# Moving the output stage's prologue into the tail of the attention stage

A Trainium2 kernel in raw Bass, reviewed for correctness before it was run.

## The reference

~~~python
import numpy as np
import jax
import jax.numpy as jnp
def _softmax(x, axis=-1):
    return jax.nn.softmax(x, axis=axis)
def _gelu(x):
    return jax.nn.gelu(x, approximate=True)
def _silu(x):
    return jax.nn.silu(x)
def _sigmoid(x):
    return jax.nn.sigmoid(x)
def _layernorm(x, axis=-1, eps=1e-05):
    m = jnp.mean(x, axis=axis, keepdims=True)
    v = jnp.var(x, axis=axis, keepdims=True)
    return (x - m) / jnp.sqrt(v + eps)
def _scatter_add(tgt, idx, src, axis=0):
    return tgt.at[idx].add(src)
def _segment_sum(src, seg, n):
    return jax.ops.segment_sum(src, seg, n)
kernel_name = 'mk_seq_preln_d1_jaxref_r8_cdaf72'
def setup_inputs(seed: int=0):
    np.random.seed(seed)
    _w = jnp.asarray
    def _L0_attn_setup():
        import jax, jax.numpy as jnp
        import numpy as np
        E = 128
        H = 16
        HD = E // H
        MAX_REL = 20
        key = jax.random.key(seed)
        ks = jax.random.split(key, 12)
        B, S = (4, 128)
        def lin_w(k):
            return jax.random.normal(k, (E, E), dtype=jnp.float32) * (1.0 / np.sqrt(E))
        return {'hidden_states': jax.random.normal(ks[0], (B, S, E), dtype=jnp.float32), 'Wq': lin_w(ks[1]), 'bq': jnp.zeros((E,), jnp.float32), 'Wk': lin_w(ks[2]), 'bk': jnp.zeros((E,), jnp.float32), 'Wv': lin_w(ks[3]), 'bv': jnp.zeros((E,), jnp.float32), 'Wo': lin_w(ks[4]), 'bo': jnp.zeros((E,), jnp.float32), 'rel_k': jax.random.uniform(ks[5], (2 * MAX_REL + 1, HD), jnp.float32, -0.24, 0.24), 'rel_v': jax.random.uniform(ks[6], (2 * MAX_REL + 1, HD), jnp.float32, -0.24, 0.24)}
    _L0_attn_in = _L0_attn_setup()
    def _L0_ffn_setup():
        import jax, jax.numpy as jnp
        import numpy as np
        DIM = 128
        HIDDEN = 384
        SCALE = 1.0 / 127.0
        def _dequant(w_int, dtype):
            return w_int.astype(dtype) * jnp.asarray(SCALE, dtype)
        key = jax.random.key(seed)
        k_x, k_g, k_u, k_d = jax.random.split(key, 4)
        x = jax.random.normal(k_x, (4, 256, DIM), dtype=jnp.float32)
        w_gate = jax.random.randint(k_g, (HIDDEN, DIM), -127, 128, dtype=jnp.int32)
        w_up = jax.random.randint(k_u, (HIDDEN, DIM), -127, 128, dtype=jnp.int32)
        w_down = jax.random.randint(k_d, (DIM, HIDDEN), -127, 128, dtype=jnp.int32)
        return {'x': x, 'w_gate': w_gate, 'w_up': w_up, 'w_down': w_down}
    _L0_ffn_in = _L0_ffn_setup()
    _d = {'L0_attn_hidden_states': _L0_attn_in['hidden_states'], 'L0_attn_Wq': _L0_attn_in['Wq'], 'L0_attn_bq': _L0_attn_in['bq'], 'L0_attn_Wk': _L0_attn_in['Wk'], 'L0_attn_bk': _L0_attn_in['bk'], 'L0_attn_Wv': _L0_attn_in['Wv'], 'L0_attn_bv': _L0_attn_in['bv'], 'L0_attn_Wo': _L0_attn_in['Wo'], 'L0_attn_bo': _L0_attn_in['bo'], 'L0_attn_rel_k': _L0_attn_in['rel_k'], 'L0_attn_rel_v': _L0_attn_in['rel_v'], 'L0_ffn_w_gate': _L0_ffn_in['w_gate'], 'L0_ffn_w_up': _L0_ffn_in['w_up'], 'L0_ffn_w_down': _L0_ffn_in['w_down']}
    _x0 = _d['L0_attn_hidden_states']
    _d['L0_attn_hidden_states'] = jax.random.normal(jax.random.fold_in(jax.random.key(seed), 1), (16, 512, 128), dtype=_x0.dtype)
    del _x0
    return _d
def reference(L0_attn_hidden_states, L0_attn_Wq, L0_attn_bq, L0_attn_Wk, L0_attn_bk, L0_attn_Wv, L0_attn_bv, L0_attn_Wo, L0_attn_bo, L0_attn_rel_k, L0_attn_rel_v, L0_ffn_w_gate, L0_ffn_w_up, L0_ffn_w_down):
    def _L0_attn_ref(hidden_states, Wq, bq, Wk, bk, Wv, bv, Wo, bo, rel_k, rel_v):
        import jax, jax.numpy as jnp
        import numpy as np
        E = 128
        H = 16
        HD = E // H
        MAX_REL = 20
        B, S, _ = hidden_states.shape
        scale = jnp.sqrt(jnp.float32(HD))
        def proj(W, b):
            return (hidden_states @ W.T + b).reshape(B, S, H, HD).transpose(0, 2, 1, 3)
        q = proj(Wq, bq)
        k = proj(Wk, bk)
        v = proj(Wv, bv)
        pos = jnp.arange(S)
        idx = jnp.clip(pos[None, :] - pos[:, None], -MAX_REL, MAX_REL) + MAX_REL
        rk2 = rel_k[idx]
        rv2 = rel_v[idx]
        attn1 = jnp.einsum('bhqd,bhkd->bhqk', q, k)
        attn2 = jnp.einsum('bhqd,qkd->bhqk', q, rk2)
        attn = jax.nn.softmax((attn1 + attn2) / scale, axis=-1)
        w1 = jnp.einsum('bhqk,bhkd->bhqd', attn, v)
        w2 = jnp.einsum('bhqk,qkd->bhqd', attn, rv2)
        x = (w1 + w2).transpose(0, 2, 1, 3).reshape(B, S, E)
        out = x @ Wo.T + bo
        return out
    def _L0_ffn_ref(x, w_gate, w_up, w_down):
        import jax, jax.numpy as jnp
        import numpy as np
        DIM = 128
        HIDDEN = 384
        SCALE = 1.0 / 127.0
        def _dequant(w_int, dtype):
            return w_int.astype(dtype) * jnp.asarray(SCALE, dtype)
        wg = _dequant(w_gate, x.dtype)
        wu = _dequant(w_up, x.dtype)
        wd = _dequant(w_down, x.dtype)
        gate = jnp.einsum('bsd,hd->bsh', x, wg)
        up = jnp.einsum('bsd,hd->bsh', x, wu)
        h = jax.nn.silu(gate) * up
        return jnp.einsum('bsh,dh->bsd', h, wd)
    x = L0_attn_hidden_states
    x = x + _L0_attn_ref(_layernorm(x, axis=-1), L0_attn_Wq, L0_attn_bq, L0_attn_Wk, L0_attn_bk, L0_attn_Wv, L0_attn_bv, L0_attn_Wo, L0_attn_bo, L0_attn_rel_k, L0_attn_rel_v)
    x = x + _L0_ffn_ref(_layernorm(x, axis=-1), L0_ffn_w_gate, L0_ffn_w_up, L0_ffn_w_down)
    return x
_drawn_inputs = setup_inputs
def setup_inputs(seed=0):
    import zlib
    import numpy as np
    out = dict(_drawn_inputs(seed))
    spreads = {'L0_attn_bq': (0.0, 0.53),
     'L0_attn_bk': (0.0, 0.8),
     'L0_attn_bv': (0.0, 0.1),
     'L0_attn_bo': (0.0, 0.1)}
    factors = {'L0_attn_rel_k': 2.784}
    for name, (base, spread) in spreads.items():
        noise = np.random.default_rng([zlib.crc32(name.encode()), seed]).standard_normal(out[name].shape)
        drawn = base * np.exp(spread * noise) if base else spread * noise
        out[name] = jnp.asarray(drawn.astype(out[name].dtype))
    for name, factor in factors.items():
        out[name] = (out[name] * factor).astype(out[name].dtype)
    return out
~~~

## The kernel before

This version passed the check below.

Parts that the change does not touch are left out, as marked.

~~~python
from contextlib import ExitStack
import numpy as np
import concourse.bass as bass
from concourse import mybir
F32 = mybir.dt.float32
BF16 = mybir.dt.bfloat16
I32 = mybir.dt.int32
ALU = mybir.AluOpType
ACT = mybir.ActivationFunctionType
AX_X, AX_XY = mybir.AxisListType.X, mybir.AxisListType.XY
ONES_BF16 = float(np.array([0x3F803F80], np.uint32).view(np.float32)[0])
P = 128
B, S, E = 16, 512, 128
H, HD = 16, 8
REL = 20
NREL = 2 * REL + 1
T = S // P
U = B * T
F = 384
FC = F // P
EPS = 1e-5
NOUT = 2 + 2
SLOTS = 6
K_SLOT = {0: (0, 3, 5), 1: (1, 4), 2: (2,)}
K_LOAD = ((0, 0, 3), (3, 0, 2), (5, 0, 1))
Q_LOAD = ((0, 0, 3), (3, 1, 2), (5, 2, 1))
NLOAD = 2 * (len(K_LOAD) + len(Q_LOAD))
PARTS = 3
OPR = SLOTS * HD
HALF = 64
HP = P // HALF
HH = H // HP
GROW = OPR
DROW = GROW + 3
ROWS = DROW + 3
HG = 8
NG = H // HG
SUB = T * NG
NBANK = 3
QB = 2
QROW = 64
QROWS = QROW * (QB - 1) + OPR
WB = 4
WR = P // (WB * HD)
CW = -(-REL // WB) * WB
# ... lines 46 to 48 left out
ZLO_W = ZLO_0
ZHI_0 = P - QB
ZHI_W = ZHI_0 + REL + P
EXT_0 = 176
EXT = 2 * EXT_0 + 1
VW = 2 * T * H * V16
VGW = VW + 2 * T * H
# ... lines 56 to 77 left out
class Memory:
    def __init__(self, nc, ctx):
        self.nc, self.ctx = nc, ctx
    def sb(self, name, shape, dt=F32):
        return self.ctx.enter_context(self.nc.sbuf_tensor(name, shape, dt))
    def ps(self, name, shape, dt=F32):
        return self.ctx.enter_context(self.nc.psum_tensor(name, shape, dt))
    def sem(self, name):
        return self.ctx.enter_context(self.nc.semaphore(name))
# ... lines 87 to 153 left out
def inverse_deviation(nc, pool, k, tmp, at, s_var, s_eps, s_rstd):
# ... lines 155 to 157 left out
    nc.gpsimd.tensor_tensor(tmp["rstd"][:, :], tmp["std"][:, :], k["root"][:, 0:1].to_broadcast([P, T]), ALU.pow).then_inc(s_rstd, 1)
def layernorm_rows(nc, x, xn, tmp):
    for t in range(T):
        ins = nc.vector.tensor_scalar(xn[:, t, :], x[:, t, :], tmp["mv"][:, t, 0:1], tmp["rstd"][:, t:t + 1],
                                      ALU.subtract, ALU.mult)
    return ins
def load_score_operands(sp, k, d, batch, p, pieces=range(NLOAD)):
    jobs = [(name, hp, slot, part, n) for hp in range(HP) for name, table in (("kop", K_LOAD), ("qop", Q_LOAD))
            for slot, part, n in table]
    for name, hp, slot, part, n in [jobs[j] for j in pieces]:
# ... lines 168 to 171 left out
        sp.dma_start(rows, src).then_inc(k["kq_in"][p], 16)
def load_values(sp, k, d, batch, p):
    sp.dma_start(k["vr"][p][:, :], d["v"][bass.ds(batch, 1)].rearrange("o p c -> (o p) c")).then_inc(k["v_in"][p], 16)
    sp.dma_start(k["vg"][p][:, VW:], d["guard"][bass.ds(batch, 1)].rearrange("o p c -> (o p) c")).then_inc(k["v_in"][p], 16)
def stage_project(nc, m, k, d):
    X, x_in = k["x"], k["x_in"]
    xn = m.sb("a_xn", [P, T, E])
    xnT = m.sb("a_xnT", [P, S])
    QF = [m.sb(f"a_qf{p}", [P, S]) for p in range(2)]
    PB = [m.sb(f"a_parts{p}", [P, 2, PARTS, S], BF16) for p in range(2)]
    GD = [m.sb(f"a_gd{p}", [P, VGW - VW]) for p in range(2)]
    VR = [m.sb(f"a_vr{p}", [P, S]) for p in range(2)]
# ... lines 184 to 189 left out
    PR = [m.ps(f"a_pr{p}", [P, 2, S]) for p in range(2)]
# ... lines 191 to 210 left out
    BYTE = float(np.float32(1.0 / 127.0))
    def at0(c):
        return At(0, c, 2, B)
    with nc.Block() as block:
        @block.sync
        def _(sp):
# ... lines 217 to 220 left out
            for n, (dst, src) in enumerate(late):
                sp.dma_start(dst, src).then_inc(s["late"], 16)
                if n == 9:
                    sp.wait_ge(s["xn"], 1)
                    load_x(at0(2))
            def step(at):
                p = at.c % 2
                if at.plus(3).exists():
                    sp.wait_ge(s["xn"], at.count(1, 2))
                    load_x(at.plus(3))
                v, guard = (d[n][bass.ds(at.count(), 1)].rearrange("o p t -> p (o t)") for n in ("v", "guard"))
# ... lines 232 to 248 left out
        def _(pe):
            def transposes(at):
                pe.wait_ge(s["xn"], at.count(1, 1))
                if at.since(1):
                    pe.wait_ge(s["xTs"], at.count())
                for t in range(T):
                    ins = nc.tensor.transpose(pT[:, t * P:(t + 1) * P], xn[:, t, :], k["ident"][:, :])
                ins.then_inc(s["xT"], 1)
            def project(at, n):
                if n == 0:
                    pe.wait_ge(s["xTs"], at.count(1, 1))
                    if at.since(1):
                        pe.wait_ge(s["devac"], at.count())
                if n == 1 and at.since(1):
                    pe.wait_ge(s["ksplit"], at.count())
                if n < 2:
                    nc.tensor.matmul((pq, pk)[n][:, :], k[("wq", "wk")[n]][:, :], xnT[:, :],
                                     start=True, stop=True).then_inc(s["proj"], 1)
                    return
                if at.since(1):
# ... lines 269 to 286 left out
            def subtract_k_part(at, part):
                pe.wait_ge(s[("kevac", "kpart")[part]], at.count(1, 1))
                nc.tensor.matmul(pk[:, :], k["minus"][:, :], PB[at.c % 2][:, 1, part, :],
                                 start=False, stop=True, skip_group_check=True).then_inc(s["kless"], 1)
            transposes(at0(0))
            for n in range(3):
# ... lines 293 to 313 left out
        @block.scalar
        def _(act):
            def rows(at):
                act.wait_ge(s["xT"], at.count(1, 1))
                if at.since(1):
                    act.wait_ge(s["proj"], at.count(3))
                nc.scalar.copy(xnT[:, :], pT[:, :]).then_inc(s["xTs"], 1)
            def part(at, n, part, bank):
                bias = k[("bq", "bk0")[n]][:, 0:1]
                return nc.scalar.activation(PB[at.c % 2][:, n, part, :], bank[:, :], ACT.Identity, bias=bias)
            def projected(at):
                act.wait_ge(s["proj"], at.count(3, 1))
                if at.since(2):
                    act.wait_ge(out[at.c % 2], at.even(1) * (16 * NOUT))
                part(at, 0, 0, pq)
                nc.scalar.activation(QF[at.c % 2][:, :], pq[:, :], ACT.Identity, bias=k["bq"][:, 0:1]).then_inc(s["qevac"], 1)
                act.wait_ge(s["proj"], at.count(3, 2))
                part(at, 1, 0, pk).then_inc(s["kevac"], 1)
                act.wait_ge(s["proj"], at.count(3, 3))
                nc.scalar.copy(VR[at.c % 2][:, :], pv[:, :]).then_inc(s["vevac"], 1)
                act.wait_ge(s["kless"], at.count(2, 1))
                part(at, 1, 1, pk).then_inc(s["kpart"], 1)
            def normalised(at):
                act.wait_ge(s["shift"], at.count(1, 1))
                if at.since(1):
                    act.wait_ge(s["xT"], at.count())
                for t in range(T):
                    ins = nc.scalar.activation(xn[:, t, :], X[at.c % 2][:, t, :], ACT.Identity,
                                               bias=tmp["shift"][:, t:t + 1], scale=tmp["rstd"][:, t:t + 1])
                ins.then_inc(s["xn"], 1)
            normalised(at0(0))
            rows(at0(0))
            normalised(at0(1))
            projected(at0(0))
            def step(at):
                if at.plus(1).exists():
                    rows(at.plus(1))
                act.wait_ge(s["kless"], at.count(2, 2))
                part(at, 1, 2, pk).then_inc(s["ksplit"], 1)
                if at.plus(2).exists():
# ... lines 354 to 356 left out
                if at.count() == 4:
                    act.wait_ge(s["late"], 16 * len(late))
                    nc.scalar.activation(k["wg"][:, :], wgi[:, :], ACT.Copy, scale=BYTE)
                if at.count() == 5:
# ... lines 361 to 365 left out
        def _(pool):
            def deviation(at):
                if at.since(1):
                    pool.wait_ge(s["xn"], at.count())
                pool.wait_ge(s["var"], at.count(1, 1))
                nc.gpsimd.tensor_tensor(tmp["less"][:, :], tmp["mv"][:, :, 0], k["neg"][:, 0:1].to_broadcast([P, T]), ALU.mult)
                inverse_deviation(nc, pool, k, tmp, at, s["var"], s["eps"], s["rstd"])
                pool.wait_ge(s["rstd"], at.count(1, 1))
                nc.gpsimd.tensor_tensor(tmp["shift"][:, :], tmp["less"][:, :], tmp["rstd"][:, :], ALU.mult).then_inc(s["shift"], 1)
            for b in range(3):
                deviation(at0(b))
# ... lines 377 to 397 left out
        def _(dve):
# ... lines 399 to 435 left out
            def statistics(at):
                p = at.c % 2
                def link(ins):
                    ins.then_inc(s["stats"], 1)
                    dve.wait_ge(s["stats"], at.count(1, 1))
# ... lines 441 to 470 left out
def stage_attend(nc, m, k, d):
    K, Q, VG = k["k"], k["q"], k["vg"]
    QD = k["qd"]
    PR = [m.sb(f"b_p{p}", [P, T, H, P]) for p in range(2)]
    WM = m.sb("b_wm", [P, P // (WR * WB), H, WB])
    VR = k["vr"]
    XT = m.sb("b_xt", [P, NQ4 * P])
    XN = [m.sb(f"b_xn{p}", [P, E]) for p in range(2)]
    RD = m.sb("b_rd", [P, H])
    MX = [m.sb(f"b_mx{p}", [P, H]) for p in range(2)]
    nm, r1 = (m.sb(f"b_{n}", [P, H]) for n in ("nm", "r1"))
    NP = m.sb("b_np", [P, HP, 6, HH], BF16)
    MT = m.sb("b_mt", [6 * H, P], BF16)
    DB = [m.sb(f"b_db{p}", [P, 3, T * H], BF16) for p in range(2)]
    DR = m.sb("b_dr", [P, T * H])
    idb = m.sb("b_idb", [P, P], BF16)
    SC = [m.ps(f"b_s{n}", [P, S]) for n in range(NBANK)]
    PA = [m.ps(f"b_a{n}", [P, S]) for n in range(NBANK)]
    PV = m.ps("b_pv", [P, NQ4 * P])
    MI = m.ps("b_mi", [P, S])
    names = ("init", "a_ready", "a_used", "half", "s_ready", "p_ready", "w_ready", "w_masked", "pv_ready", "xt_ready", "rd",
             "mp_ready", "mt_ready", "mt_copied", "xtt_ready", "norm", "m_in",
             "qd_ready", "v_ready", "guard", "ends")
    s = {n: m.sem("b_s_" + n) for n in names}
    xo_out = k["xo_out"]
    kq_in, v_in = k["kq_in"], k["v_in"]
    NKQ = NLOAD
    NGD = 3
    NEND = 3
    NSR = 2 * SUB
    NQD = HP * QB
    SCALE = float(1.0 / np.sqrt(np.float32(HD)))
    PER = 2 * T
    LEAD = 2
    UB = 2 * SUB
    def at0(c):
        return At(0, c, PER, U)
    EARLY = HH // 2
# ... lines 509 to 535 left out
    with nc.Block() as block:
        @block.sync
        def _(sp):
            def guard_rows(at):
                sp.wait_ge(s["mt_copied"], at.count(1, 1))
                p, i = (at.c // T) % 2, at.c % T
                for hp in range(HP):
                    sp.dma_start(Q[p][HALF * hp + GROW:HALF * hp + ROWS, :, hp, i * P:(i + 1) * P],
                                 MT[hp * 6 * HH:(hp + 1) * 6 * HH, :]).then_inc(s["m_in"], 16)
            def operands(at, pieces):
                b = at.c // T + 1
# ... lines 547 to 552 left out
            def unit(at):
# ... lines 554 to 564 left out
                if ahead:
                    for c in range(3, (SUB, NLOAD - SUB)[i]):
                        chunk(c)
                        operands(first, range(c + SUB * i, c + SUB * i + 1))
                if i == 2 and at.since(T) and at.plus(T).exists():
                    load_values(sp, k, d, at.it * 2 + at.c // T + 1, (at.c // T + 1) % 2)
                if at.count() == 4 * T:
                    for p in range(2):
                        sp.wait_ge(xo_out[p], 16 * T)
                if at.since(2):
                    sp.wait_ge(s["norm"], at.count(1, -1))
                    sp.dma_start(d["xo"][bass.ds(at.count(1, -2), 1)].rearrange("o p c -> (o p) c"), XN[at.c % 2][:, :])\
                        .then_inc(xo_out[at.c % 2], 16)
            run_all(unit, PER, U)
            for p in range(2):
                load_rows(sp, k, d, p, p)
            for u in (U - 2, U - 1):
                sp.wait_ge(s["norm"], u + 1)
                sp.dma_start(d["xo"][u], XN[u % 2][:, :]).then_inc(xo_out[u % 2], 16)
        @block.gpsimd
        def _(pool):
            def end_parts(at):
                p = (at.c // T) % 2
                batch = at.it * 2 + at.c // T
                pd = VG[p][:, VW + T * H:VW + 2 * T * H]
                one = k["one"][:, 0:1].to_broadcast([P, T * H])
                pool.wait_ge(v_in[p], (at.even(T) + 1) * 32)
                nc.gpsimd.tensor_tensor(DB[p][:, 0, :], pd, one, ALU.mult).then_inc(s["ends"], 1)
                pool.wait_ge(s["ends"], batch * NEND + 1)
                nc.gpsimd.tensor_tensor(DR[:, :], pd, DB[p][:, 0, :], ALU.subtract)
                nc.gpsimd.tensor_tensor(DB[p][:, 1, :], pd, DB[p][:, 0, :], ALU.subtract).then_inc(s["ends"], 1)
                pool.wait_ge(s["ends"], batch * NEND + 2)
                nc.gpsimd.tensor_tensor(DB[p][:, 2, :], DR[:, :], DB[p][:, 1, :], ALU.subtract).then_inc(s["ends"], 1)
            def guard_parts(at):
                p, i = (at.c // T) % 2, at.c % T
                if i == 0:
                    end_parts(at)
                def link(n, ins):
                    ins.then_inc(s["guard"], 1)
                    pool.wait_ge(s["guard"], at.count(NGD, n))
                pool.wait_ge(s["a_used"], HP * (place[at.count(), HH - 1] + 1))
                if i == 0:
                    pool.wait_ge(s["ends"], (at.it * 2 + at.c // T + 1) * NEND)
# ... lines 608 to 619 left out
            def query_blocks(at):
# ... lines 621 to 629 left out
                for hp in range(HP):
                    one = bc(k["one"][HALF * hp:HALF * hp + OPR, 0:1].to_broadcast([OPR, HH]), 2, P // QB)
                    for j in range(QB):
                        src = Q[p][HALF * hp:HALF * hp + OPR, :, hp, i * P + j:(i + 1) * P:QB]
                        dst = QD[at.c % 2][QROW * j:QROW * j + OPR, :, :].rearrange("p (hh hp) t -> p hp hh t", hp=HP)[:, hp, :, j:P:QB]
                        nc.gpsimd.tensor_tensor(dst, src, one, ALU.mult).then_inc(s["qd_ready"], 1)
                        pool.wait_ge(s["qd_ready"], at.count(NQD, hp * QB + j + 1))
            def values(at):
# ... lines 638 to 645 left out
            guard_parts(at0(0))
            def unit(at):
                if at.since(1):
                    query_blocks(at)
                if at.c % T == 0:
                    values(at)
                if at.plus(1).exists():
                    guard_parts(at.plus(1))
            run_all(unit, PER, U)
        @block.tensor
        def _(pe):
            def row_pair(v, hh):
                p, i, n = (v.c // T) % 2, v.c % T, HP * place[v.count(), hh]
                if i == 0 and hh == 0:
                    pe.wait_ge(kq_in[p], (v.even(T) + 1) * (16 * NKQ))
                if n + HP > NBANK:
                    pe.wait_ge(s["a_used"], n + HP - NBANK)
                for hp in range(HP):
                    r = slice(HALF * hp, HALF * hp + OPR)
                    nc.tensor.matmul(PA[(n + hp) % NBANK][:, :], Q[p][r, hh, hp, i * P:(i + 1) * P], K[p][r, hh, :],
                                     start=True, stop=True).then_inc(s["a_ready"], 1)
            def row_pairs_ahead(at, c):
                for u, hh in pairs_beside(at, c):
# ... lines 669 to 707 left out
            def scores(at, c):
# ... lines 709 to 722 left out
                if not window(t, i):
                    row_pairs_ahead(at, c)
                    both_halves(at, c, (0, 1), True).then_inc(s["s_ready"], 2)
                    return
                both_halves(at, c, (0, 1), True).then_inc(s["half"], 1)
                row_pairs_ahead(at, c)
                pe.wait_ge(s["half"], halves_done(at, c))
# ... lines 730 to 765 left out
                ins.then_inc(s["pv_ready"], 1)
            def guard_transpose(at):
                pe.wait_ge(s["mp_ready"], at.count(1, 1))
                nc.tensor.transpose(MIB, NP[:, :, :, :].rearrange("p hp c hh -> p (hp c hh)"), idb[:, :]).then_inc(s["mt_ready"], 1)
            def output_transposes(at):
                pe.wait_ge(s["xt_ready"], at.count(1, 1))
                for g in range(NQ4):
                    ins = nc.tensor.transpose(MI[:, g * P:(g + 1) * P], XT[:, g * P:(g + 1) * P], k["ident"][:, :])
                ins.then_inc(s["xtt_ready"], 1)
            MIB = MI[0:6 * H, 0:P // 2].bitcast(BF16)
            for n, (u, hh) in enumerate(order[:HH + EARLY]):
                row_pair(at0(u), hh)
                if n == HH + 1:
                    pe.wait_ge(s["init"], 1)
                    guard_transpose(at0(0))
            def unit(at):
                before = at.plus(-1)
                for c in range(SUB):
                    scores(at, c)
# ... lines 785 to 800 left out
                        if at.plus(1).exists():
                            pe.wait_ge(s["mt_copied"], at.count(1, 2))
                        output_transposes(before)
                    if c == 4:
                        value_products(at, 0)
                    if c in (5, 6):
                        value_products(at, 1, range(H // NQ4)[2 * (c - 5):2 * (c - 4)])
                    if c == 7:
                        value_products(at, 2)
            run_all(unit, PER, U)
            end = at0(U - 1)
            value_products(end, T - 1)
            pe.wait_ge(s["norm"], U - 1)
            relative_values(end)
            relative_value_sums(end)
            output_transposes(end)
        @block.scalar
        def _(act):
            def exponentials(at, c):
                t, g, i = c // NG, c % NG, at.c % T
                if c == 0 and at.since(2):
                    act.wait_ge(s["w_ready"], at.count(1, -1))
                for n in range(2):
                    act.wait_ge(s["s_ready"], at.count(NSR, 2 * c + n + 1))
                    src = SC[bank_of(at, 2 * c + n)][:, :]
                    if t == i:
# ... lines 827 to 836 left out
            def guard_copy(at):
                act.wait_ge(s["mt_ready"], at.count(1, 1))
                if at.since(1):
                    act.wait_ge(s["m_in"], at.count(32))
                nc.scalar.copy(MT[:, :], MI[0:6 * H, 0:P // 2].bitcast(BF16)).then_inc(s["mt_copied"], 1)
            def output_copy(at):
                act.wait_ge(s["pv_ready"], at.count(1, 1))
                if at.since(1):
                    act.wait_ge(s["xtt_ready"], at.count(1))
                nc.scalar.copy(XT[:, :], PV[:, :]).then_inc(s["xt_ready"], 1)
            guard_copy(at0(0))
            def unit(at):
                for c in range(SUB):
                    exponentials(at, c)
                    if c == 2 and at.plus(-1).exists():
                        output_copy(at.plus(-1))
                    if c == (2 if at.since(1) else 5) and at.plus(1).exists():
                        guard_copy(at.plus(1))
            run_all(unit, PER, U)
            output_copy(at0(U - 1))
        @block.vector
        def _(dve):
            nc.vector.memset(PV[:, :], 0.0)
            nc.vector.tensor_copy(idb[:, :], k["ident"][:, :]).then_inc(s["init"], 1)
            def row_max(v, hh):
                n = HP * place[v.count(), hh]
                for hp in range(HP):
# ... lines 864 to 867 left out
                    nc.vector.tensor_reduce(MX[v.c % 2][:, h:h + 1], PA[(n + hp) % NBANK][:, :], AX_X, ALU.max,
                                            negate=True).then_inc(s["a_used"], 1)
            def keep_values(at):
                dve.wait_ge(s["w_ready"], at.count(1, 1))
                if at.since(1):
                    dve.wait_ge(s["pv_ready"], at.count(1))
                nc.vector.tensor_tensor(WM[:, :, :, :].rearrange("p g h q -> p (g h) q"),
                                        MI[:, :].rearrange("p (n q) -> p n q", q=WB),
                                        bc(k["wmask"][:, :], 1, S // WB), ALU.mult).then_inc(s["w_masked"], 1)
            def normalise(at):
                dve.wait_ge(s["xtt_ready"], at.count(1, 1))
                v = MI[:, :].rearrange("p (n c) -> p n c", c=32)
                nc.vector.reciprocal(RD[:, :], v[:, :, HD]).then_inc(s["rd"], 1)
                dve.wait_ge(s["rd"], at.count(1, 1))
                if at.since(2):
                    dve.wait_ge(xo_out[at.c % 2], at.even(1) * 16)
                xn = XN[at.c % 2][:, :].rearrange("p (a g d) -> p g a d", a=NQ4, d=HD)
                nc.vector.tensor_tensor(xn, MI[:, :].rearrange("p (g a c) -> p g a c", g=NQ4, a=NQ4)[:, :, :, 0:HD],
                                        bc(RD[:, :].rearrange("p (g a) -> p g a", g=NQ4), 3, HD), ALU.mult).then_inc(s["norm"], 1)
            for u, hh in order[:HH + EARLY]:
                row_max(at0(u), hh)
            def unit(at):
                before = at.plus(-1)
                for c in range(SUB):
                    for u, hh in pairs_beside(at, c):
                        row_max(at.plus(u - at.count()), hh)
                    if before.exists():
                        if c == 1:
                            keep_values(before)
                        if c == 3:
                            normalise(before)
            run_all(unit, PER, U)
            end = at0(U - 1)
            keep_values(end)
            normalise(end)
def load_rows(sp, k, d, batch, p):
    sp.dma_start(k["xa"][p][:, :, :], d["xo"][bass.ds(batch * T, T)].rearrange("t p e -> p t e")).then_inc(k["rows_in"][p], 16)
    sp.dma_start(k["x"][p][:, :, :], d["x"][bass.ds(batch, 1)].rearrange("o (t p) e -> p (o t) e", p=P)).then_inc(k["rows_in"][p], 16)
def stage_output(nc, m, k, d):
    XA, X, x_in = k["xa"], k["x"], k["rows_in"]
    X1 = [m.sb(f"c_x1{p}", [P, T, E]) for p in range(2)]
    XNT = [m.sb(f"c_xnT{p}", [P, S]) for p in range(2)]
    xn, fin, aT = m.sb("c_xn", [P, T, E]), m.sb("c_fin", [P, T, E]), m.sb("c_aT", [P, S])
    sg, hh = m.sb("c_sg", [P, FC, S]), m.sb("c_hh", [P, FC, S])
    tmp = {"st": m.sb("c_st", [P, T, 6]), "mv": m.sb("c_mv", [P, T, 2]), "std": m.sb("c_std", [P, T]),
           "rstd": m.sb("c_rstd", [P, T]), "gap": m.sb("c_gap", [P, 1])}
    pA, pT, py, po = (m.ps(f"c_p{n}", [P, S]) for n in ("a", "t", "y", "o"))
    PG, PU = ([m.ps(f"c_p{n}{p}", [P, S]) for p in range(2)] for n in "gu")
    names = ("xb", "aT", "aTs", "y", "x1", "var", "eps", "rstd", "xn", "xT", "xTs", "gate", "up", "silu", "hid",
             "down", "fin", "out", "dv")
    s = {n: m.sem("c_s_" + n) for n in names}
    def at0(c):
        return At(0, c, 2, B)
    with nc.Block() as block:
        @block.sync
        def _(sp):
            def step(at):
                if at.plus(2).exists():
                    sp.wait_ge(s["x1"], at.count(1, 1))
                    if at.count() == 0:
                        for p in range(2):
                            sp.wait_ge(k["xo_out"][p], 16 * U // 2)
                    load_rows(sp, k, d, at.count() + 2, at.c % 2)
                sp.wait_ge(s["fin"], at.count(1, 1))
                sp.dma_start(d["out"][bass.ds(at.count(), 1)].rearrange("o (t p) e -> p (o t) e", p=P), fin[:, :, :]).then_inc(s["out"], 16)
            run_all(step, 2, B)
            sp.wait_ge(s["out"], 16 * B)
        @block.gpsimd
        def _(pool):
            def biased(at):
                x = X[at.c % 2]
                pool.wait_ge(x_in[at.c % 2], at.even(1) * 32 + 32)
                nc.gpsimd.tensor_tensor(x[:, :, :], x[:, :, :], bc(k["bo"][:, :], 1, T), ALU.add).then_inc(s["xb"], 1)
            def deviation(at):
                inverse_deviation(nc, pool, k, tmp, at, s["var"], s["eps"], s["rstd"])
            biased(at0(0))
            deviation(at0(0))
            biased(at0(1))
            def step(at):
                if at.plus(1).exists():
                    deviation(at.plus(1))
                if at.plus(2).exists():
                    biased(at.plus(2))
            run_all(step, 2, B)
        @block.tensor
        def _(pe):
            def attention_transposes(at):
                pe.wait_ge(x_in[at.c % 2], at.even(1) * 32 + 32)
                if at.since(1):
                    pe.wait_ge(s["aTs"], at.count())
                for t in range(T):
                    ins = nc.tensor.transpose(pA[:, t * P:(t + 1) * P], XA[at.c % 2][:, t, :], k["ident"][:, :])
                ins.then_inc(s["aT"], 1)
            def output_projection(at):
                pe.wait_ge(s["aTs"], at.count(1, 1))
                if at.since(1):
                    pe.wait_ge(s["x1"], at.count())
                for t in range(T):
                    ins = nc.tensor.matmul(py[:, t * P:(t + 1) * P], aT[:, t * P:(t + 1) * P], k["wo"][:, :], start=True, stop=True)
                ins.then_inc(s["y"], 1)
            def row_transposes(at):
                pe.wait_ge(s["xn"], at.count(1, 1))
                if at.since(1):
                    pe.wait_ge(s["xTs"], at.count())
                for t in range(T):
                    ins = nc.tensor.transpose(pT[:, t * P:(t + 1) * P], xn[:, t, :], k["ident"][:, :])
                ins.then_inc(s["xT"], 1)
            def gate_and_up(at, c):
                n = (at.c * FC + c) % 2
                if c == 0:
                    pe.wait_ge(s["xTs"], at.count(1, 1))
                if c >= 2 or at.since(1):
                    pe.wait_ge(s["hid"], at.count(FC, c - 1))
                nc.tensor.matmul(PG[n][:, :], k["wg"][:, c * P:(c + 1) * P], XNT[at.c % 2][:, :], start=True, stop=True).then_inc(s["gate"], 1)
                nc.tensor.matmul(PU[n][:, :], k["wu"][:, c * P:(c + 1) * P], XNT[at.c % 2][:, :], start=True, stop=True).then_inc(s["up"], 1)
            def down(at, c):
                pe.wait_ge(s["hid"], at.count(FC, c + 1))
                if c == 0 and at.since(1):
                    pe.wait_ge(s["fin"], at.count())
                for t in range(T):
                    ins = nc.tensor.matmul(po[:, t * P:(t + 1) * P], hh[:, c, t * P:(t + 1) * P], k["wd"][:, c, :],
                                           start=c == 0 and t == 0, stop=c == FC - 1, skip_group_check=True)
                if c == FC - 1:
                    ins.then_inc(s["down"], 1)
            attention_transposes(at0(0))
            output_projection(at0(0))
            attention_transposes(at0(1))
            row_transposes(at0(0))
            def step(at):
                after = at.plus(1)
                if after.exists():
                    output_projection(after)
                for c in range(FC):
                    gate_and_up(at, c)
                if at.plus(2).exists():
                    attention_transposes(at.plus(2))
                for c in range(FC):
# ... lines 1005 to 1009 left out
        def _(act):
            def transposed_attention(at):
                act.wait_ge(s["aT"], at.count(1, 1))
                if at.since(1):
                    act.wait_ge(s["y"], at.count())
                nc.scalar.copy(aT[:, :], pA[:, :]).then_inc(s["aTs"], 1)
            def transposed_rows(at):
                act.wait_ge(s["xT"], at.count(1, 1))
                nc.scalar.copy(XNT[at.c % 2][:, :], pT[:, :]).then_inc(s["xTs"], 1)
            transposed_attention(at0(0))
            transposed_attention(at0(1))
            transposed_rows(at0(0))
            def step(at):
                for c in range(FC):
                    act.wait_ge(s["gate"], at.count(FC, c + 1))
                    if at.since(1):
                        act.wait_ge(s["hid"], at.count(FC, c - FC + 1))
                    nc.scalar.activation(sg[:, c, :], PG[(at.c * FC + c) % 2][:, :], ACT.Silu).then_inc(s["silu"], 1)
                if at.plus(2).exists():
                    transposed_attention(at.plus(2))
                if at.plus(1).exists():
# ... lines 1031 to 1033 left out
        def _(dve):
            def residual(at):
                p = at.c % 2
                if at.since(2):
                    dve.wait_ge(s["fin"], at.count(1, -1))
                dve.wait_ge(s["y"], at.count(1, 1))
                dve.wait_ge(s["xb"], at.count(1, 1))
                nc.vector.tensor_tensor(X1[p][:, :, :], py[:, :].rearrange("p (t e) -> p t e", t=T), X[p][:, :, :], ALU.add).then_inc(s["x1"], 1)
                dve.wait_ge(s["x1"], at.count(1, 1))
                def link(ins):
                    ins.then_inc(s["dv"], 1)
                    dve.wait_ge(s["dv"], at.count(1, 1))
                layernorm_statistics(nc, X1[p], tmp, link, s["var"])
            def normalise(at):
                dve.wait_ge(s["rstd"], at.count(1, 1))
                if at.since(1):
                    dve.wait_ge(s["xT"], at.count())
                layernorm_rows(nc, X1[at.c % 2], xn, tmp).then_inc(s["xn"], 1)
            def hidden(at, c):
                dve.wait_ge(s["silu"], at.count(FC, c + 1))
                dve.wait_ge(s["up"], at.count(FC, c + 1))
                if at.since(1):
                    dve.wait_ge(s["down"], at.count())
                nc.vector.tensor_tensor(hh[:, c, :], sg[:, c, :], PU[(at.c * FC + c) % 2][:, :], ALU.mult).then_inc(s["hid"], 1)
            residual(at0(0))
            normalise(at0(0))
            def step(at):
                after = at.plus(1)
                if after.exists():
                    residual(after)
                hidden(at, 0)
                hidden(at, 1)
                if after.exists():
                    normalise(after)
                hidden(at, 2)
                dve.wait_ge(s["down"], at.count(1, 1))
                if at.since(1):
                    dve.wait_ge(s["out"], at.count(16))
                nc.vector.tensor_tensor(fin[:, :, :], po[:, :].rearrange("p (t e) -> p t e", t=T), X1[at.c % 2][:, :, :],
                                        ALU.add).then_inc(s["fin"], 1)
            run_all(step, 2, B)
def program(nc, d):
    for name, shape, dt in (("qop", (B, PARTS, P, S), BF16), ("kop", (B, PARTS, P, S), BF16),
                            ("v", (B, P, S), F32), ("guard", (B, P, VGW - VW), F32), ("xo", (U, P, E), F32)):
        d[name] = nc.dram_tensor("scratch_" + name, shape, dt, kind="Internal").ap()
    with ExitStack() as keep:
        m = Memory(nc, keep)
        k = {"ident": m.sb("ident", [P, P]), "wmask": m.sb("wmask", [P, WB]),
             "red": m.sb("red", [P, WR, V16]), "z": m.sb("z", [P, ZLO_W + ZHI_W], BF16),
             "tvd": m.sb("tvd", [P, P * HD]), "tvm": m.sb("tvm", [P, CW * HD]), "tvp": m.sb("tvp", [P, CW * HD]),
             "wq": m.sb("wq", [P, P]), "wk": m.sb("wk", [P, P]), "wv": m.sb("wv", [P, P]), "wo": m.sb("wo", [P, P]),
             "bq": m.sb("bq", [P, 1]), "bk0": m.sb("bk0", [P, 1]), "relend": m.sb("relend", [P, H]),
             "bv2": m.sb("bv2", [P, 2, P]), "bo": m.sb("bo", [P, P]), "relbd": m.sb("relbd", [P, 2, H * REL], BF16),
             "wg": m.sb("wg", [P, F]), "wu": m.sb("wu", [P, F]), "wd": m.sb("wd", [P, FC, P]),
             "x": [m.sb(f"x{p}", [P, T, E]) for p in range(2)], "x_in": [m.sem(f"x_in{p}") for p in range(2)],
             "xa": [m.sb(f"xa{p}", [P, T, E]) for p in range(2)], "rows_in": [m.sem(f"rows_in{p}") for p in range(2)],
             "eps": m.sb("eps", [P, 1]), "root": m.sb("root", [P, 1]), "neg": m.sb("neg", [P, 1]), "one": m.sb("one", [P, 1]),
             "minus": m.sb("minus", [P, P], BF16),
             "stored": [m.sem(f"stored{p}") for p in range(2)], "xo_out": [m.sem(f"xo_out{p}") for p in range(2)],
             "kq_in": [m.sem(f"kq_in{p}") for p in range(2)], "v_in": [m.sem(f"v_in{p}") for p in range(2)],
             "vr": [m.sb(f"vr{p}", [P, S]) for p in range(2)],
             "k": [m.sb(f"k{p}", [P, HH, S], BF16) for p in range(2)],
             "q": [m.sb(f"q{p}", [P, HH, HP, S], BF16) for p in range(2)],
             "qd": [m.sb(f"qd{p}", [P, H, P], BF16) for p in range(2)],
             "vg": [m.sb(f"vg{p}", [P, VGW]) for p in range(2)]}
        for stage in (setup_constants, stage_project, stage_attend, stage_output):
            with ExitStack() as ctx:
                stage(nc, Memory(nc, ctx), k, d)
def kernel(**inputs):
# ... lines 1103 to 1109 left out
    arrays = {
# ... lines 1111 to 1115 left out
        "rkj": np.tile(rel_k[[0, NREL - 1]].T, (SLOTS, 1)),
# ... lines 1117 to 1122 left out
    d = {n[3:]: nc.dram_tensor(n, v.shape, mybir.dt.from_np(v.dtype), kind="ExternalInput").ap() for n, v in arrays.items()}
    d["out"] = nc.dram_tensor("out", (B, S, E), F32, kind="ExternalOutput").ap()
# ... lines 1125 to 1128 left out
~~~

## The change

The change starts the output stage early. Attention rows and residual inputs of the first two batches are loaded in mid-attention. Batch 0's transposes, output projection, residual and layernorm, plus batch 1's transposes, run beside the last two attention units in the three row-max PSUM banks, which are idle by then. The output stage's semaphores and the `x1`, `xnT` and `aT` buffers move to program scope, so its loop continues from the counts already reached. A dummy Silu on ScalarE warms the activation table before the stage begins.

~~~diff
--- before.py
+++ after.py
@@ -492,8 +492,14 @@
              "mp_ready", "mt_ready", "mt_copied", "xtt_ready", "norm", "m_in",
              "qd_ready", "v_ready", "guard", "ends")
     s = {n: m.sem("b_s_" + n) for n in names}
     xo_out = k["xo_out"]
+    o, XA, X, rows_in = k["out"], k["xa"], k["x"], k["rows_in"]
+    X1, XNT, aT = k["x1"][0], k["xnT"][0], k["aT"]
+    XL = m.sb("b_xl", [P, T, E])
+    warm = m.sb("b_warm", [P, 1])
+    tmp = {"st": m.sb("b_st", [P, T, 6]), "mv": m.sb("b_mv", [P, T, 2]), "std": m.sb("b_std", [P, T]),
+           "rstd": m.sb("b_rstd", [P, T]), "gap": m.sb("b_gap", [P, 1])}
     kq_in, v_in = k["kq_in"], k["v_in"]
     NKQ = NLOAD
     NGD = 3
     NEND = 3
@@ -570,15 +576,17 @@
                     load_values(sp, k, d, at.it * 2 + at.c // T + 1, (at.c // T + 1) % 2)
                 if at.count() == 4 * T:
                     for p in range(2):
                         sp.wait_ge(xo_out[p], 16 * T)
+                if i == 3 and at.c // T in (8, 9):
+                    load_attention(sp, k, d, at.c // T - 8, at.c // T - 8)
+                if i == 3 and at.c // T in (10, 11):
+                    load_input(sp, k, d, at.c // T - 10, at.c // T - 10)
                 if at.since(2):
                     sp.wait_ge(s["norm"], at.count(1, -1))
                     sp.dma_start(d["xo"][bass.ds(at.count(1, -2), 1)].rearrange("o p c -> (o p) c"), XN[at.c % 2][:, :])\
                         .then_inc(xo_out[at.c % 2], 16)
             run_all(unit, PER, U)
-            for p in range(2):
-                load_rows(sp, k, d, p, p)
             for u in (U - 2, U - 1):
                 sp.wait_ge(s["norm"], u + 1)
                 sp.dma_start(d["xo"][u], XN[u % 2][:, :]).then_inc(xo_out[u % 2], 16)
         @block.gpsimd
@@ -651,8 +659,12 @@
                     values(at)
                 if at.plus(1).exists():
                     guard_parts(at.plus(1))
             run_all(unit, PER, U)
+            for p in range(2):
+                pool.wait_ge(rows_in[p], 32)
+                nc.gpsimd.tensor_tensor(X[p][:, :, :], X[p][:, :, :], bc(k["bo"][:, :], 1, T), ALU.add).then_inc(o["xb"], 1)
+            inverse_deviation(nc, pool, k, tmp, at0(0), o["var"], o["eps"], o["rstd"])
         @block.tensor
         def _(pe):
             def row_pair(v, hh):
                 p, i, n = (v.c // T) % 2, v.c % T, HP * place[v.count(), hh]
@@ -771,8 +783,27 @@
                 pe.wait_ge(s["xt_ready"], at.count(1, 1))
                 for g in range(NQ4):
                     ins = nc.tensor.transpose(MI[:, g * P:(g + 1) * P], XT[:, g * P:(g + 1) * P], k["ident"][:, :])
                 ins.then_inc(s["xtt_ready"], 1)
+            def first_attention_transposes(p):
+                pe.wait_ge(rows_in[p], 32)
+                if p == 0:
+                    pe.wait_ge(s["a_used"], HP * HH * U)
+                else:
+                    pe.wait_ge(o["aTs"], 1)
+                for t in range(T):
+                    ins = nc.tensor.transpose(PA[0][:, t * P:(t + 1) * P], XA[p][:, t, :], k["ident"][:, :])
+                ins.then_inc(o["aT"], 1)
+            def first_projection():
+                pe.wait_ge(o["aTs"], 1)
+                for t in range(T):
+                    ins = nc.tensor.matmul(PA[1][:, t * P:(t + 1) * P], aT[:, t * P:(t + 1) * P], k["wo"][:, :], start=True, stop=True)
+                ins.then_inc(o["y"], 1)
+            def first_row_transposes():
+                pe.wait_ge(o["xn"], 1)
+                for t in range(T):
+                    ins = nc.tensor.transpose(PA[2][:, t * P:(t + 1) * P], XL[:, t, :], k["ident"][:, :])
+                ins.then_inc(o["xT"], 1)
             MIB = MI[0:6 * H, 0:P // 2].bitcast(BF16)
             for n, (u, hh) in enumerate(order[:HH + EARLY]):
                 row_pair(at0(u), hh)
                 if n == HH + 1:
@@ -806,8 +837,16 @@
                     if c in (5, 6):
                         value_products(at, 1, range(H // NQ4)[2 * (c - 5):2 * (c - 4)])
                     if c == 7:
                         value_products(at, 2)
+                    if at.count() == U - 2 and c == 7:
+                        first_attention_transposes(0)
+                    if at.count() == U - 1:
+                        if c == 1:
+                            first_projection()
+                            first_attention_transposes(1)
+                        if c == 5:
+                            first_row_transposes()
             run_all(unit, PER, U)
             end = at0(U - 1)
             value_products(end, T - 1)
             pe.wait_ge(s["norm"], U - 1)
@@ -843,12 +882,26 @@
                 act.wait_ge(s["pv_ready"], at.count(1, 1))
                 if at.since(1):
                     act.wait_ge(s["xtt_ready"], at.count(1))
                 nc.scalar.copy(XT[:, :], PV[:, :]).then_inc(s["xt_ready"], 1)
+            def first_attention(p):
+                act.wait_ge(o["aT"], p + 1)
+                if p == 1:
+                    act.wait_ge(o["y"], 1)
+                nc.scalar.copy(aT[:, :], PA[0][:, :]).then_inc(o["aTs"], 1)
+            def first_rows():
+                act.wait_ge(o["xT"], 1)
+                nc.scalar.copy(XNT[:, :], PA[2][:, :]).then_inc(o["xTs"], 1)
             guard_copy(at0(0))
             def unit(at):
                 for c in range(SUB):
                     exponentials(at, c)
+                    if at.count() == U - 1:
+                        if c in (0, 3):
+                            first_attention(c // 3)
+                        if c == 7:
+                            first_rows()
+                            nc.scalar.activation(warm[:, :], k["one"][:, :], ACT.Silu)
                     if c == 2 and at.plus(-1).exists():
                         output_copy(at.plus(-1))
                     if c == (2 if at.since(1) else 5) and at.plus(1).exists():
                         guard_copy(at.plus(1))
@@ -883,8 +936,20 @@
                     dve.wait_ge(xo_out[at.c % 2], at.even(1) * 16)
                 xn = XN[at.c % 2][:, :].rearrange("p (a g d) -> p g a d", a=NQ4, d=HD)
                 nc.vector.tensor_tensor(xn, MI[:, :].rearrange("p (g a c) -> p g a c", g=NQ4, a=NQ4)[:, :, :, 0:HD],
                                         bc(RD[:, :].rearrange("p (g a) -> p g a", g=NQ4), 3, HD), ALU.mult).then_inc(s["norm"], 1)
+            def first_residual():
+                dve.wait_ge(o["y"], 1)
+                dve.wait_ge(o["xb"], 1)
+                nc.vector.tensor_tensor(X1[:, :, :], PA[1][:, :].rearrange("p (t e) -> p t e", t=T), X[0][:, :, :], ALU.add).then_inc(o["x1"], 1)
+                dve.wait_ge(o["x1"], 1)
+                def link(ins):
+                    ins.then_inc(o["dv"], 1)
+                    dve.wait_ge(o["dv"], 1)
+                layernorm_statistics(nc, X1, tmp, link, o["var"])
+            def first_normalise():
+                dve.wait_ge(o["rstd"], 1)
+                layernorm_rows(nc, X1, XL, tmp).then_inc(o["xn"], 1)
             for u, hh in order[:HH + EARLY]:
                 row_max(at0(u), hh)
             def unit(at):
                 before = at.plus(-1)
@@ -895,28 +960,32 @@
                         if c == 1:
                             keep_values(before)
                         if c == 3:
                             normalise(before)
+                    if at.count() == U - 1 and c == 1:
+                        first_residual()
+                    if at.count() == U - 1 and c == 3:
+                        first_normalise()
             run_all(unit, PER, U)
             end = at0(U - 1)
             keep_values(end)
             normalise(end)
-def load_rows(sp, k, d, batch, p):
+OUT_SIGNALS = ("xb", "aT", "aTs", "y", "x1", "var", "eps", "rstd", "xn", "xT", "xTs", "gate", "up", "silu", "hid",
+               "down", "fin", "out", "dv")
+def load_attention(sp, k, d, batch, p):
     sp.dma_start(k["xa"][p][:, :, :], d["xo"][bass.ds(batch * T, T)].rearrange("t p e -> p t e")).then_inc(k["rows_in"][p], 16)
+def load_input(sp, k, d, batch, p):
     sp.dma_start(k["x"][p][:, :, :], d["x"][bass.ds(batch, 1)].rearrange("o (t p) e -> p (o t) e", p=P)).then_inc(k["rows_in"][p], 16)
 def stage_output(nc, m, k, d):
     XA, X, x_in = k["xa"], k["x"], k["rows_in"]
-    X1 = [m.sb(f"c_x1{p}", [P, T, E]) for p in range(2)]
-    XNT = [m.sb(f"c_xnT{p}", [P, S]) for p in range(2)]
-    xn, fin, aT = m.sb("c_xn", [P, T, E]), m.sb("c_fin", [P, T, E]), m.sb("c_aT", [P, S])
+    X1, XNT, aT = k["x1"], k["xnT"], k["aT"]
+    xn, fin = m.sb("c_xn", [P, T, E]), m.sb("c_fin", [P, T, E])
     sg, hh = m.sb("c_sg", [P, FC, S]), m.sb("c_hh", [P, FC, S])
     tmp = {"st": m.sb("c_st", [P, T, 6]), "mv": m.sb("c_mv", [P, T, 2]), "std": m.sb("c_std", [P, T]),
            "rstd": m.sb("c_rstd", [P, T]), "gap": m.sb("c_gap", [P, 1])}
     pA, pT, py, po = (m.ps(f"c_p{n}", [P, S]) for n in ("a", "t", "y", "o"))
     PG, PU = ([m.ps(f"c_p{n}{p}", [P, S]) for p in range(2)] for n in "gu")
-    names = ("xb", "aT", "aTs", "y", "x1", "var", "eps", "rstd", "xn", "xT", "xTs", "gate", "up", "silu", "hid",
-             "down", "fin", "out", "dv")
-    s = {n: m.sem("c_s_" + n) for n in names}
+    s = k["out"]
     def at0(c):
         return At(0, c, 2, B)
     with nc.Block() as block:
         @block.sync
@@ -926,9 +995,10 @@
                     sp.wait_ge(s["x1"], at.count(1, 1))
                     if at.count() == 0:
                         for p in range(2):
                             sp.wait_ge(k["xo_out"][p], 16 * U // 2)
-                    load_rows(sp, k, d, at.count() + 2, at.c % 2)
+                    load_attention(sp, k, d, at.count() + 2, at.c % 2)
+                    load_input(sp, k, d, at.count() + 2, at.c % 2)
                 sp.wait_ge(s["fin"], at.count(1, 1))
                 sp.dma_start(d["out"][bass.ds(at.count(), 1)].rearrange("o (t p) e -> p (o t) e", p=P), fin[:, :, :]).then_inc(s["out"], 16)
             run_all(step, 2, B)
             sp.wait_ge(s["out"], 16 * B)
@@ -939,11 +1009,8 @@
                 pool.wait_ge(x_in[at.c % 2], at.even(1) * 32 + 32)
                 nc.gpsimd.tensor_tensor(x[:, :, :], x[:, :, :], bc(k["bo"][:, :], 1, T), ALU.add).then_inc(s["xb"], 1)
             def deviation(at):
                 inverse_deviation(nc, pool, k, tmp, at, s["var"], s["eps"], s["rstd"])
-            biased(at0(0))
-            deviation(at0(0))
-            biased(at0(1))
             def step(at):
                 if at.plus(1).exists():
                     deviation(at.plus(1))
                 if at.plus(2).exists():
@@ -988,12 +1055,8 @@
                     ins = nc.tensor.matmul(po[:, t * P:(t + 1) * P], hh[:, c, t * P:(t + 1) * P], k["wd"][:, c, :],
                                            start=c == 0 and t == 0, stop=c == FC - 1, skip_group_check=True)
                 if c == FC - 1:
                     ins.then_inc(s["down"], 1)
-            attention_transposes(at0(0))
-            output_projection(at0(0))
-            attention_transposes(at0(1))
-            row_transposes(at0(0))
             def step(at):
                 after = at.plus(1)
                 if after.exists():
                     output_projection(after)
@@ -1015,11 +1078,8 @@
                 nc.scalar.copy(aT[:, :], pA[:, :]).then_inc(s["aTs"], 1)
             def transposed_rows(at):
                 act.wait_ge(s["xT"], at.count(1, 1))
                 nc.scalar.copy(XNT[at.c % 2][:, :], pT[:, :]).then_inc(s["xTs"], 1)
-            transposed_attention(at0(0))
-            transposed_attention(at0(1))
-            transposed_rows(at0(0))
             def step(at):
                 for c in range(FC):
                     act.wait_ge(s["gate"], at.count(FC, c + 1))
                     if at.since(1):
@@ -1054,10 +1114,8 @@
                 dve.wait_ge(s["up"], at.count(FC, c + 1))
                 if at.since(1):
                     dve.wait_ge(s["down"], at.count())
                 nc.vector.tensor_tensor(hh[:, c, :], sg[:, c, :], PU[(at.c * FC + c) % 2][:, :], ALU.mult).then_inc(s["hid"], 1)
-            residual(at0(0))
-            normalise(at0(0))
             def step(at):
                 after = at.plus(1)
                 if after.exists():
                     residual(after)
@@ -1086,8 +1144,10 @@
              "bv2": m.sb("bv2", [P, 2, P]), "bo": m.sb("bo", [P, P]), "relbd": m.sb("relbd", [P, 2, H * REL], BF16),
              "wg": m.sb("wg", [P, F]), "wu": m.sb("wu", [P, F]), "wd": m.sb("wd", [P, FC, P]),
              "x": [m.sb(f"x{p}", [P, T, E]) for p in range(2)], "x_in": [m.sem(f"x_in{p}") for p in range(2)],
              "xa": [m.sb(f"xa{p}", [P, T, E]) for p in range(2)], "rows_in": [m.sem(f"rows_in{p}") for p in range(2)],
+             "x1": [m.sb(f"x1{p}", [P, T, E]) for p in range(2)], "xnT": [m.sb(f"xnT{p}", [P, S]) for p in range(2)],
+             "aT": m.sb("aT", [P, S]), "out": {n: m.sem("c_s_" + n) for n in OUT_SIGNALS},
              "eps": m.sb("eps", [P, 1]), "root": m.sb("root", [P, 1]), "neg": m.sb("neg", [P, 1]), "one": m.sb("one", [P, 1]),
              "minus": m.sb("minus", [P, P], BF16),
              "stored": [m.sem(f"stored{p}") for p in range(2)], "xo_out": [m.sem(f"xo_out{p}") for p in range(2)],
              "kq_in": [m.sem(f"kq_in{p}") for p in range(2)], "v_in": [m.sem(f"v_in{p}") for p in range(2)],
~~~

## The check

The check is the build for the chip, then a run in the instruction-level simulator with its race detector on. The run must end, and the outputs must be finite and agree with the reference within bounds. The ways it can end:

A. it passes
B. a data race: two accesses to the same memory (SBUF, PSUM or DRAM) that nothing orders, a PSUM bank conflict among them
C. a semaphore race: a wait that different increments can meet, or an increment or clear that is not ordered with a wait and can change what the wait sees
D. deadlock or hang: instructions wait on each other for ever, whether the build finds the cycle, the simulator stops, or the run times out
E. NaN or inf turns up in an output or on the way
F. wrong values: finite, but they differ from the reference by more than the check allows
G. a read of memory that was never written or still holds another tile's data, or an access out of bounds
H. the build refuses the kernel: no space, an operand or instruction that the hardware rules do not allow, or a check of the builder such as low-precision accumulation
I. the chip stops the program with an error

## The review, before the run

**Row-max banks.** `PA[0..2]` were written only by `row_pair` and read only by `row_max`, in the code shown. There are U·HH = 512 pairs, so 1024 increments of `a_used`. `first_attention_transposes(0)` waits `HP * HH * U` = 1024.

Twelve pairs run up front, twelve beside unit 0 and eight beside each of units 1 to 61. By the end of unit 61 that is 12 + 12 + 8·61 = 512, and none is left for unit 62. PE has therefore issued every pair before it waits at unit 62, c == 7, and DVE can drain them. PE is in order, so this wait also covers `PA[1]` and `PA[2]`.

The second use of `PA[0]` waits `aTs >= 1`. `aT` is overwritten only after `y >= 1`, when the projection has read it.

**Cycles in unit 63.**
- PE c == 1 needs `aTs` from ACT c == 0, which needs scores and the transposes behind `aT`, both already issued.
- DVE c == 1 needs `y` from PE c == 1 and `xb` from the Pool tail.
- DVE c == 3 needs `rstd`, from Pool after `var`.
- PE c == 5 needs `xn` from DVE c == 3. That sits behind `normalise(before)`, whose transposes PE issues before its c == 4 work.
- ACT c == 3 needs `aT` = 2 and `y` = 1, both from PE c == 1. ACT c == 7 needs `xT` from PE c == 5.
- Pool reaches its tail after `query_blocks` of unit 63, which waits for nothing new.

No cycle appears.

**Counts carried over.** Attention leaves `aT` = 2, `aTs` = 2, `y` = 1, `xb` = 2, and `x1`, `dv`, `var`, `eps`, `rstd`, `xn`, `xT`, `xTs` = 1. That is exactly what the four removed prologues produced. The first output step then asks for `aTs >= 2`, `xb >= 2` and `xTs >= 1`. Transposes of batch 2 wait `rows_in[0] >= 64`, which is 32 from attention plus 32 from the reload.

**DMA.** `load_attention` reads `xo` units 0–7. SP waited at unit 16 for `16 * T` on each parity, which is those eight stores. Later stores go to other rows. Each `rows_in[p]` gets 16 + 16, and every wait asks for the full 32. X and XA have no other user in the attention code shown.

**Least trusted place.** `if i == 3 and at.c // T in (8, 9):` and its partner for 10 and 11 need `at.c` to count over all 64 units. Neighbouring lines write the batch as `at.it * 2 + at.c // T`, and PER is 8.

If `run_all` passes a local c in 0..7, the quotient is only 0 or 1 and none of the four loads is issued. PE would then wait on `rows_in[0]` for ever at unit 62. If `run_all` passes `At(0, c, …)` with c up to 63, the loads fall at units 35, 39, 43 and 47, long before use.

The class and `run_all` are not shown. The tail already uses `at0(U - 1)`, a static unit as it = 0 with a global c. `place[v.count(), hh]` proves that the loop is unrolled in Python. Both fit the global reading without proving it.

**Pool increments.** Two `xb` increments follow each other with no wait on `xb` between them. They come from one engine in order and touch different tensors, so `xb >= 1` means X[0].

**Space.** Program scope grows by about 10 KiB per partition and attention by about 2 KiB more. With 64 KiB for PR, 32 for q and 16 for k, the estimate is near 185 KiB. The Trainium skill's SBUF page gives about 208 KiB usable. PSUM stays at eight banks. The names `x10` and `x11` do not clash with `x0` and `x1`.

**In-flight stores at stage end.** The last XN stores may overlap the output stage. XN lies about 68 KiB past the stage base and the output stage is now smaller, so it does not reach them.

**Numerics and initialisation.** The operations are the same fp32 ones as before. Each reused bank is written over all 512 columns before it is read. `warm` is never read.

A 0.62, B 0.05, C 0.03, D 0.22, E 0.005, F 0.02, G 0.015, H 0.035, I 0.005

Forecast: A

## The result

The version deadlocked.

~~~text
DeadlockException: Deadlock detected!
simulate(): machine quiescent with 16 timeline(s) still parked — deadlock:
  core 0 I-2651: parked on SemWait { wait: SyncWait { sync_type: semaphore, id: 175, ant_name: Some("b_s_norm"), wait_mode: sem_ge_imm, wait_value: Some(63), wait_reg: None }, receive_overhead_ns: 0 }
  core 0 I-27820: parked on SemWait { wait: SyncWait { sync_type: semaphore, id: 102, ant_name: Some("rows_in0"), wait_mode: sem_ge_imm, wait_value: Some(32), wait_reg: None }, receive_overhead_ns: 12 }
  core 0 I-30704: parked on SemWait { wait: SyncWait { sync_type: semaphore, id: 164, ant_name: Some("b_s_s_ready"), wait_mode: sem_ge_imm, wait_value: Some(1009), wait_reg: None }, receive_overhead_ns: 8 }
  core 0 I-30706: parked on DeviceAcquire { device: Engine { engine: Activation, component: WAIT_STAGE }, role: OTHER, parts: DeviceParts { mask: 65535, mode: 0 } }
  core 0 I-30708: parked on DeviceAcquire { device: Engine { engine: Activation, component: WAIT_STAGE }, role: OTHER, parts: DeviceParts { mask: 65535, mode: 0 } }
  core 0 I-30710: parked on DeviceAcquire { device: Engine { engine: Activation, component: WAIT_STAGE }, role: OTHER, parts: DeviceParts { mask: 65535, mode: 0 } }
  core 0 I-30712: parked on DeviceAcquire { device: Engine { engine: Activation, component: WAIT_STAGE }, role: OTHER, parts: DeviceParts { mask: 65535, mode: 0 } }
  core 0 I-30714: parked on DeviceAcquire { device: Engine { engine: Activation, component: WAIT_STAGE }, role: OTHER, parts: DeviceParts { mask: 65535, mode: 0 } }
  core 0 I-30716: parked on DeviceAcquire { device: Engine { engine: Activation, component: WAIT_STAGE }, role: OTHER, parts: DeviceParts { mask: 65535, mode: 0 } }
  core 0 I-30718: parked on DeviceAcquire { device: Engine { engine: Activation, component: WAIT_STAGE }, role: OTHER, parts: DeviceParts { mask: 65535, mode: 0 } }
  core 0 I-33357: parked on SemWait { wait: SyncWait { sync_type: semaphore, id: 166, ant_name: Some("b_s_w_ready"), wait_mode: sem_ge_imm, wait_value: Some(63), wait_reg: None }, receive_overhead_ns: 11 }
  core 0 I-33392: parked on DeviceAcquire { device: Engine { engine: Pool, component: WAIT_STAGE }, role: OTHER, parts: DeviceParts { mask: 65535, mode: 0 } }
  core 0 I-4333: parked on SemWait { wait: SyncWait { sync_type: semaphore, id: 102, ant_name: Some("rows_in0"), wait_mode: sem_ge_imm, wait_value: Some(32), wait_reg: None }, receive_overhead_ns: 35 }
  core 0 I-4335: parked on DeviceAcquire { device: Engine { engine: Pool, component: WAIT_STAGE }, role: OTHER, parts: DeviceParts { mask: 65535, mode: 0 } }
[cut]
~~~

## The repair

A later version passed the same check. Against the failing version:

~~~diff
--- before.py
+++ after.py
@@ -571,22 +571,22 @@
                 if ahead:
                     for c in range(3, (SUB, NLOAD - SUB)[i]):
                         chunk(c)
                         operands(first, range(c + SUB * i, c + SUB * i + 1))
                 if i == 2 and at.since(T) and at.plus(T).exists():
                     load_values(sp, k, d, at.it * 2 + at.c // T + 1, (at.c // T + 1) % 2)
                 if at.count() == 4 * T:
                     for p in range(2):
                         sp.wait_ge(xo_out[p], 16 * T)
-                if i == 3 and at.c // T in (8, 9):
-                    load_attention(sp, k, d, at.c // T - 8, at.c // T - 8)
-                if i == 3 and at.c // T in (10, 11):
-                    load_input(sp, k, d, at.c // T - 10, at.c // T - 10)
+                if i == 3 and at.count() // T in (8, 9):
+                    load_attention(sp, k, d, at.count() // T - 8, at.count() // T - 8)
+                if i == 3 and at.count() // T in (10, 11):
+                    load_input(sp, k, d, at.count() // T - 10, at.count() // T - 10)
                 if at.since(2):
                     sp.wait_ge(s["norm"], at.count(1, -1))
                     sp.dma_start(d["xo"][bass.ds(at.count(1, -2), 1)].rearrange("o p c -> (o p) c"), XN[at.c % 2][:, :])\
                         .then_inc(xo_out[at.c % 2], 16)
             run_all(unit, PER, U)
             for u in (U - 2, U - 1):
                 sp.wait_ge(s["norm"], u + 1)
                 sp.dma_start(d["xo"][u], XN[u % 2][:, :]).then_inc(xo_out[u % 2], 16)
         @block.gpsimd
~~~

## Why

The fault is in two conditions on SP:

`if i == 3 and at.c // T in (8, 9):`
`if i == 3 and at.c // T in (10, 11):`

`run_all` is not printed, but the neighbouring code, the result and the repair show that `at.c` is the place within one period. The period is `PER = 2 * T`, which is 8 units. The trip number is `at.it`, which is why the neighbouring code names a batch as `at.it * 2 + at.c // T`. So `at.c // T` is 0 or 1 on every trip, and never 8, 9, 10 or 11. None of the four loads is emitted.

The change also removed the two `load_rows(sp, k, d, p, p)` calls after the loop. They had been the only loads that raised `rows_in` in this stage, so `rows_in[0]` stays at 0.

The message fits engine by engine. The tool does not name the engine of a semaphore wait; the values, read with the code, do.

- **SP** is parked on `b_s_norm` at 63. In the loop it waits `at.count(1, -1)`, which is at most 62. Of SP's waits shown, `sp.wait_ge(s["norm"], u + 1)` with u = 62 gives 63. PE's tail also waits for 63, `pe.wait_ge(s["norm"], U - 1)`, but PE stands earlier, as below. SP has therefore passed every place where a load could have been issued.
- **PE** issues the scores of unit 62, c == 7, and then `first_attention_transposes(0)`. Its first line is `pe.wait_ge(rows_in[p], 32)`. That is one of the two waits on `rows_in0`.
- **Pool** finishes `run_all` and meets `pool.wait_ge(rows_in[p], 32)` with p = 0. That is the other.
- **ACT** waits for `s_ready` at 1009 = 16 · 63 + 1, the first score of unit 63. It has seen all 1008 of units 0 to 62, so PE stopped between the last score of unit 62 and the first of unit 63.
- **DVE** waits for `w_ready` at 63, from `keep_values(before)` in unit 63, c == 1. PE would have to get past its own wait to raise it.

The order closes the ring. PE waits for loads that SP never issued. DVE waits for PE. SP's tail waits for `normalise` of unit 62, which DVE runs in unit 63, c == 3, after the `keep_values` where it stands. The next code on SP that raises `rows_in` is in `stage_output`, behind that tail. It also waits on `x1`, which needs PE to go on.

The repair replaces `at.c` with `at.count()` in both conditions and in the arguments of both calls. `at.count()` is the unit number over the whole run. The loads now fall at units 35, 39, 43 and 47 with batches 0, 1, 0 and 1. Each `rows_in[p]` gets 16 + 16 = 32, the value that PE and Pool ask for.

The arguments had to change with the conditions, since `at.c // T - 8` would be -8 or -7. `i` could stay, because `PER` is a multiple of `T`. The attention loads come after the wait at `at.count() == 4 * T`, which already requires the stores of units 0 to 7. This cures the fault; the waits themselves are untouched. No other line of the shown repair has another purpose.

Some points are not settled. The list of parked timelines is cut, two of the sixteen are not printed, and it is not shown which code the Pool entry I-33392 belongs to. `rows_in1` was also left without its loads, but its waits come later in code order on both engines and do not appear in the printed part.

## On a chip

A chip would hang as well: no DMA that raises `rows_in0` is in the program before the waits, so PE and Pool would wait until the run times out. This rests on the code, and on the Trainium skill's page on debugging hangs, which lists unsatisfiable semaphore waits among the causes of a kernel hang; it was not run on a chip.

## The review in hindsight

The review found the line, named it as least trusted and worked out the failing branch: "the quotient is only 0 or 1 and none of the four loads is issued", with PE waiting on `rows_in[0]` at unit 62. It then forecast A, with D at 0.22.

The wrong step is "Both fit the global reading without proving it." Neither fact bears on the question. `at0(U - 1)` builds an `At` by hand and says nothing of what `run_all` passes, and an unrolled loop can carry a local `c` as easily as a global one.

The class and `run_all` are left out, but the visible lines leaned the other way. `load_values` two statements above uses `at.it * 2 + at.c // T + 1`, and Pool has `batch = at.it * 2 + at.c // T`. With a global `c`, `at.it` would have to be 0 on every trip and that term would do nothing. The condition directly above the added lines, `if at.count() == 4 * T:`, uses `at.count()` where a unit number of the whole run is meant.

Nothing printed contradicts the rest of the trace: the places of the loads under the intended reading, 35, 39, 43 and 47, are those the repair gives.

## What to carry to other kernels

When a transfer is moved from straight-line code into a condition inside a loop, work out the range of the index in that condition and count on how many trips it is true; a condition that is never true removes the transfer, and here the build raised no error over it. Where a loop carries both a local position and a trip number, see how neighbouring lines form the global index and require new lines to form it the same way. Then set the number of increments really issued against the first wait, especially when the old unconditional source is deleted in the same change.
